# A change to a kernel

A Trainium2 kernel in raw Bass. Each change is traced through the code before it is run; then its result is given, and at the end why.

## The inputs

From the reference program:

~~~python
kernel_name = 'mk_prb_d4_jaxref_r8_775e81'
~~~

The reference program's inputs, by name, type and shape:

~~~text
L0_attn_inputs: float32 [16, 256, 128]
L0_attn_W_in: float32 [128, 512]
L0_attn_K_conv: float32 [4, 1, 256]
L0_attn_b_conv: float32 [256]
L0_attn_W_x: float32 [128, 96]
L0_attn_W_dt: float32 [64, 256]
L0_attn_b_dt: float32 [256]
L0_attn_A_log: float32 [256, 16]
L0_attn_D: float32 [256]
L0_attn_W_out: float32 [256, 128]
L0_attn_b_out: float32 [128]
L0_ffn_norm_weight: float32 [128]
L0_ffn_router_weight: float32 [16, 128]
L0_ffn_router_bias: float32 [16]
L0_ffn_fc1_weight: float32 [12, 512, 128]
L0_ffn_fc1_bias: float32 [12, 512]
L0_ffn_fc2_weight: float32 [12, 128, 512]
L0_ffn_fc2_bias: float32 [12, 128]
L0_ffn_constant_vectors: float32 [2, 128]
L1_attn_Wq: float32 [128, 128]
L1_attn_bq: float32 [128]
L1_attn_Wk: float32 [128, 128]
L1_attn_bk: float32 [128]
L1_attn_Wv: float32 [128, 128]
L1_attn_bv: float32 [128]
L1_attn_Wo: float32 [128, 128]
L1_attn_bo: float32 [128]
L1_ffn_w1: float32 [8, 352, 128]
L1_ffn_w2: float32 [8, 128, 352]
L1_ffn_w3: float32 [8, 352, 128]
L1_ffn_new_w1: float32 [1, 352, 128]
L1_ffn_new_w2: float32 [1, 128, 352]
L1_ffn_new_w3: float32 [1, 352, 128]
L1_ffn_gate_weight: float32 [8, 128]
L1_ffn_new_gate_weight: float32 [1, 128]
L1_ffn_gate_bias: float32 [1]
L2_attn_w_qkv: float32 [128, 384]
L2_attn_b_qkv: float32 [384]
L2_attn_a_q: float32 [8, 16]
L2_attn_b_q: float32 [16, 8]
L2_attn_a_v: float32 [8, 16]
L2_attn_b_v: float32 [16, 8]
L2_attn_w_proj: float32 [128, 128]
L2_attn_b_proj: float32 [128]
L2_ffn_ln_g: float32 [128]
L2_ffn_ln_b: float32 [128]
L2_ffn_attn_w: float32 [128, 128]
L2_ffn_attn_b: float32 [128]
L2_ffn_gate_w: float32 [128, 8]
L2_ffn_w1: float32 [8, 128, 512]
L2_ffn_b1: float32 [8, 512]
L2_ffn_w2: float32 [8, 512, 128]
L2_ffn_b2: float32 [8, 128]
L2_ffn_next_w: float32 [128, 128]
L2_ffn_next_b: float32 [128]
L3_attn_ln_g: float32 [128]
L3_attn_ln_b: float32 [128]
L3_attn_W_in: float32 [128, 640]
L3_attn_b_in: float32 [640]
L3_attn_W_out: float32 [256, 128]
L3_attn_b_out: float32 [128]
L3_attn_gamma_q: float32 [128]
L3_attn_beta_q: float32 [128]
L3_attn_gamma_k: float32 [128]
L3_attn_beta_k: float32 [128]
L3_ffn_wg: float32 [128, 8]
L3_ffn_w1: float32 [8, 128, 512]
L3_ffn_b1: float32 [8, 512]
L3_ffn_w2: float32 [8, 512, 128]
L3_ffn_b2: float32 [8, 128]
~~~

## The kernel

This version passes the check below. Parts that the changes do not touch are left out, as marked.

~~~python
from collections import namedtuple
from contextlib import ExitStack, contextmanager
import concourse.bass as bass
from concourse import mybir
F32 = mybir.dt.float32
BF16 = mybir.dt.bfloat16
I32 = mybir.dt.int32
ALU = mybir.AluOpType
ACT = mybir.ActivationFunctionType
AX_X = mybir.AxisListType.X
P = 128
D = 128
BATCH, T = 16, 256
N = BATCH * T
NT = N // P
QT = T // P
HEADS = 16
# ... lines 18 to 36 left out
class Chain:
    def __init__(self, eng, sem, base=0):
        self.eng, self.sem, self.base, self.n = eng, sem, base, 0
# ... lines 40 to 42 left out
    def wait(self):
        self.eng.wait_ge(self.sem, self.base + self.n)
# ... lines 45 to 48 left out
def section(nc, title, *names):
    sems = [nc.alloc_semaphore(f"{title}_{n}") for n in names]
    with ExitStack() as ctx:
        def sb(name, shape, dt=F32):
            return ctx.enter_context(nc.sbuf_tensor(f"{title}_{name}", shape, dt))
# ... lines 54 to 58 left out
def setup(nc, g, t, x_in):
    with section(nc, "setup", "filled", "consts") as s, nc.Block() as block:
        @block.sync
        def _(sp):
            n = NT // len(x_in)
            for i, arrived in enumerate(x_in):
                sp.dma_start(g.x[:, i * n:(i + 1) * n, :],
# ... lines 66 to 85 stand in the diff
    nc.gpsimd.tensor_copy(g.xn_row[:, :, WEIGHT], w).then_inc(marked, 1)
def normalise(nc, g, title, src, dst, dst_t, scale_col=None, bias_col=None, pool_job=None,
              router=None, n_exp=0, disp=None, arriving=(), router_scale=None, prefetch=None, second=None, raw=False,
              table=None, beside=None):
# ... lines 90 to 92 left out
    with section(nc, title, "cols_in", "stats_done", "aggr_done", "var_ready", "std_ready", "rstd_step", "xn_ready",
# ... lines 94 to 105 left out
        second_row = second is not None and second.row is not None
# ... lines 107 to 112 left out
        job = beside(s, s.sb) if beside else None
        groups = 2 * NT // G if beside else NT // G
        def row_bank(b):
            return 1 + b % (LB - 1)
        with nc.Block() as block:
# ... lines 118 to 248 left out
            def _(act):
# ... lines 250 to 263 left out
                for b in range(NT // G):
# ... lines 265 to 269 left out
                    if scale_col is not None:
                        nc.scalar.activation(to, g.ps[:, b % LB, :], ACT.Identity, scale=cols[:, 0:1],
                                             bias=cols[:, 1:2]).then_inc(s.t_ready, 1)
# ... lines 273 to 302 left out
def mamba_front(nc, g, t, u, gate_d, delta, bc_d, r, disp, ybuf, scattered, f):
    SHIFTS = ((1, 0), (0, -1), (2, 1), (3, 2))
    AT_COUNT, AT_SIGMOID = 3, 3
    CH = 512
    NCH = N // CH
    W = 2 * DS
    FROM, BESIDE = 6, 5
    GROUP, LAG = 8, 8
    with section(nc, "front", *ROUTE, "xz_ready", "gate_ready", "gate_out0", "gate_out1", "act_done", "biased",
# ... lines 312 to 315 left out
        consts = s.sb("consts", [P, 2, D])
# ... lines 317 to 323 left out
        with ExitStack() as early:
            job = routing(nc, g, s, lambda name, shape, dt=F32: early.enter_context(
                nc.sbuf_tensor(f"route0_{name}", shape, dt)), t, "route0", E0, 2, CAP0, FIRST_MLP0, r, banks=(4, 5),
# ... lines 327 to 335 left out
        def before(ch):
# ... lines 337 to 339 left out
        with nc.Block() as block:
# ... lines 341 to 481 left out
            def _(dve):
                def take(ch):
                    dve.wait_ge(s.dt_ready, ch + 1)
                    if ch >= 2:
                        dve.wait_ge(s.z_ready, ch - 1)
                        dve.wait_ge(bc_out[ch % 2], ch // 2 * 16)
                    nc.vector.tensor_copy(dtx[:, ch % 2], g.ps[:, dt_bank(ch), :]).then_inc(s.dtx_done, 1)
                    nc.vector.tensor_copy(bc[:, ch % 2], g.ps[0:W, bc_bank(ch), :]).then_inc(s.bc_done, 1)
# ... lines 490 to 535 left out
def mamba_scan(nc, g, t, u, gate_d, delta, bc_d, disp, ybuf, r, scattered, f):
# ... lines 537 to 546 left out
    TURN, UP, DOWN = 0, (1, 2, 4, 5), (6, 7)
# ... lines 548 to 550 left out
    NGRP = NT // GRP
# ... lines 552 to 557 left out
    with section(nc, "scan", *names, "skip_made", "zeroed", "du_ready", "bu_made",
# ... lines 559 to 578 left out
        rows_in, stored = s.sems[:NGRP], (s.stored0, s.stored1)
# ... lines 580 to 599 left out
        with nc.Block() as block:
# ... lines 601 to 807 left out
            def _(act):
# ... lines 809 to 821 left out
                def expert(q):
# ... lines 823 to 828 left out
                    for half in range(2):
# ... lines 830 to 837 left out
                        if e is not None:
                            act.wait_ge(s.h_ready, e * FC + direct + 1)
                            nc.scalar.activation(eht[:, direct, :], g.ps[:, EB, :], ACT.Gelu,
                                                 bias=ew[:, e % 2, B1 + direct:B1 + direct + 1]).then_inc(s.act_done, 1)
                            act.wait_ge(s.h_kept, 2 * e + half + 1)
                            nc.scalar.activation(eht[:, kept, :], eht[:, kept, :], ACT.Gelu,
                                                 bias=ew[:, e % 2, B1 + kept:B1 + kept + 1]).then_inc(s.act_done, 1)
# ... lines 845 to 873 left out
            def _(dve):
# ... lines 875 to 881 left out
                def product(q):
                    dve.wait_ge(s.scan_done, q + 1)
                    dve.wait_ge(c_in[q % HELD], (q // HELD + 1) * 16)
                    if q >= RING:
                        dve.wait_ge(s.sum_done, (q - RING + 1) * DC)
                    v.tensor_tensor(hc[:, q % RING], decays(q), c_rows[:, q % HELD, None, :].to_broadcast([P, DC, TT]),
                                    ALU.mult).then_inc(s.hc_ready, 1)
# ... lines 889 to 912 left out
def scatter(nc, pool, done, src, disp, r, top, tiles=range(NT)):
# ... lines 914 to 926 left out
def routing(nc, g, s, sb, t, title, n_exp, top, cap, first, r, banks=(1, 2), scale=None):
    E, K = n_exp, top
    LB, (POS, TOT) = 7, banks
    biased = title in ("route0", "route1")
    bias = r.bias if title == "route0" else sb("bias", [P, E])
# ... lines 932 to 965 left out
    def tensor(pe):
        pe.wait_ge(s.r_chosen, 1)
        ch = chosen[:].rearrange("p t e -> p (t e)")
        nc.tensor.matmul(g.ps[:, POS, 0:NT * E], g.before[:], ch, start=True, stop=True)
        nc.tensor.matmul(g.ps[:, TOT, 0:NT * E], g.ones_b[:], ch, start=True, stop=True).then_inc(s.r_pos, 1)
# ... lines 971 to 978 left out
    def vector(dve):
        vector_choice(dve)
        vector_place(dve)
# ... lines 982 to 1114 left out
    def tensor(pe):
        job.tensor(pe)
        mix.tensor(pe)
    def vector(dve):
        job.vector_choice(dve)
        mix.first(dve)
        job.vector_place(dve)
        mix.last(dve)
# ... lines 1123 to 1126 left out
def grouped(nc, g, s, sb, disp, ybuf, r, w13, w2):
# ... lines 1128 to 1136 left out
    stored = (s.stored0, s.stored1)
# ... lines 1138 to 1222 left out
    def vector(dve):
        def take(j):
            if j >= NJ:
                return
            dve.wait_ge(s.turned, j + 1)
            nc.vector.tensor_copy(xt[:, j % 2, :], g.ps[:, 4 * (j % 2), 0:P]).then_inc(s.xt_ready, 1)
        def gated(j):
            if j >= NJ:
                return
            p = j % 2
            dve.wait_ge(s.a_ready, j + 1)
            if j >= 2:
                dve.wait_ge(s.ht_turned, j - 1)
            nc.vector.tensor_tensor(h[:, p, :], g.ps[:, 4 * p + 2, 0:H1], a[:, p, :], ALU.mult).then_inc(s.h_ready, 1)
        def give(j):
            if j < 0:
                return
            p = j % 2
            dve.wait_ge(s.y_ready, j + 1)
            if j >= 2:
                dve.wait_ge(stored[p], j // 2 * 16)
            nc.vector.tensor_scalar(yo[:, p, :], g.ps[:, 4 * p, P:2 * P], xin[:, j % AHEAD1, WEIGHT:WEIGHT + 1], None,
                                    ALU.mult).then_inc(s.y_out, 1)
        take(0)
        take(1)
        gated(0)
        for j in range(NJ):
            give(j - 2)
            take(j + 2)
            gated(j + 1)
        give(NJ - 2)
        give(NJ - 1)
# ... lines 1255 to 1266 left out
def layer1(nc, g, t, m_out):
    with ExitStack() as c:
# ... lines 1269 to 1284 left out
        def prologue(loads, fill):
            with section(nc, "mixes", "mix_in0", "mix_in1") as mixes:
# ... lines 1287 to 1293 left out
                normalise(nc, g, "norm1", g.x, g.xn, g.xn_t, router=t["f1_gate"], n_exp=E1, disp=disp, prefetch=prefetch,
                          pool_job=pool_job, raw=True, table=ACT.Sigmoid,
                          beside=lambda s, sb: route_and_mix(nc, g, s, sb, t, r, k, mixes.sems, m_out, weights))
# ... lines 1297 to 1310 left out
def gated_and_experts(nc, g, t, out, disp, ybuf, r):
# ... lines 1312 to 1320 left out
    NGRP = NT // GRP
# ... lines 1322 to 1324 left out
    with section(nc, "gau", *ROUTE, *names, "w_in", "xs_ready", "turned", "xt_ready",
# ... lines 1326 to 1339 left out
        ex_in, ew_in, stored = (s.ex_in0, s.ex_in1, s.ex_in2), (s.ew_in0, s.ew_in1), (s.stored0, s.stored1)
# ... lines 1341 to 1378 left out
        with nc.Block() as block:
# ... lines 1380 to 1562 left out
            def _(act):
# ... lines 1564 to 1573 left out
                def take_turned(b):
# ... lines 1575 to 1579 left out
                    nc.scalar.activation(xt[:, b % 4], g.ps[:, turn_bank(b), 0:T], ACT.Identity, scale=ln_g[:],
                                         bias=ln_b[:]).then_inc(s.xt_ready, 1)
                def silu_uz(b):
# ... lines 1583 to 1591 left out
                    for c in range(EC):
                        ins = nc.scalar.activation(ut[:, b % 2, c, :], g.ps[:, U_BANK, c * T:(c + 1) * T], ACT.Silu,
                                                   bias=bu[:, c:c + 1])
# ... lines 1595 to 1602 left out
                def hidden(c, half):
# ... lines 1604 to 1608 left out
                    for f in (2 * half, 2 * half + 1):
                        act.wait_ge(s.h_ready, 4 * c + f + 1)
                        nc.scalar.activation(eht[:, c % 2, f, 0:n * P], g.ps[:, H_BANK + f % 2, 0:n * P], ACT.Relu,
                                             bias=ew[:, e % 2, B1 + f:B1 + f + 1]).then_inc(s.act_done, 1)
# ... lines 1613 to 1638 left out
            def _(dve):
# ... lines 1640 to 1691 left out
                def take_result(c):
# ... lines 1693 to 1696 left out
                    if c >= 2:
                        dve.wait_ge(stored[c % 2], landed(c % 2, c // 2))
# ... lines 1699 to 1711 left out
                for step in range(STEPS):
# ... lines 1713 to 1717 left out
                    elif j == 1:
                        make_qk(b + 1)
                        residual(b)
                    elif j == 2:
# ... lines 1722 to 1725 left out
                    take_result(c - 1)
                    for n in combined_at(step):
                        combine(n)
# ... lines 1729 to 1748 stand in the diff
                sp.wait_ge(stored[0], 32)
            if EARLY <= ch < EARLY + 4:
                early_load(sp, (ch - EARLY) // 2, (ch - EARLY) % 2)
    def chunk_stored(eng, ch):
        eng.wait_ge(stored[ch % PB], (ch // PB + 1) * 32)
# ... lines 1754 to 1822 stand in the diff
    return job
def attention(nc, g, title, prologue, project, wv, bv, wo, bo, q_parts, k_parts, causal, scale, moe=None, disp=None,
              ybuf=None, r=None, dense=None):
    PAIRS = HEADS // 2
    NP = BATCH * PAIRS
    NG = HEADS // 4
    LEAD = 12
# ... lines 1830 to 1833 left out
    W = 3 * P if causal else 2 * T
    LOADS = 12 * 16
    OT0, OT1, BACK, TURN, VALUES, OUT = 2, 3, 4, 5, 6, 7
    MISC = 7
    O_BANK = 6
    FILLS = BUFS + 3
    MID = (6 if moe else 4) * PAIRS
    GRP = 4
# ... lines 1842 to 1847 stand in the diff
                  "y_ready", "y_out", "stored0", "stored1", "combined"]
    if dense:
        names += ["fc_in", "fw_in0", "fw_in1", "f_r2", "f_sqrt", "f_xs", "f_turned", "f_x2", "f_att", "f_xa", "f_up", "f_act",
                  "f_y", "f_yt", "f_z", "f_zb", "f_zg", "f_added"]
    with section(nc, title, *names, *PROJECT, "w_in", "filled", "ones_set", "consts", "biased", "qk_in0", "qk_in1", "qk_in2", "qk_in3",
                 "mx_in0", "mx_in1", "m_ready", "m_taken", "m_step", "nm_ready", "turned_nm", "mt_ready",
# ... lines 1854 to 1859 left out
        qs = s.sb("qs", [P, BUFS, PAIRS, T], BF16)
        ks = s.sb("ks", [P, BUFS, PAIRS, T], BF16)
        vx = s.sb("vx", [P, 2, QT, HEADS, P // 4])
        mb = s.sb("mb", [P, 2, PAIRS, 2 * (3 if causal else 2)])
        if causal:
# ... lines 1865 to 1868 left out
        mx_in = (s.mx_in0, s.mx_in1)
# ... lines 1870 to 1872 left out
        def weights(sp):
            for i in range(2):
                sp.dma_start(p_w[:, i, :], project[2 * i]).then_inc(s.p_w_in, 16)
                sp.dma_start(p_b[:, i:i + 1], project[2 * i + 1]).then_inc(s.p_w_in, 16)
            for dst, src in ((bo_s, bo), (wv_s, wv), (wo_s, wo), (bv_s, bv)):
                sp.dma_start(dst[:], src).then_inc(s.w_in, 16)
        def load_half(sp, b, half):
            tok, p, at = slice(b * T, (b + 1) * T), b % BUFS, half * HR
            for row, n in ((0, 3), (3, 2), (5, 1)):
                sp.dma_start(qs[at + row * HD:at + (row + n) * HD, p], q_parts[
                    0:n, :, tok].rearrange("a (d g j) t -> g (a d) j t", g=2, j=PAIRS)[half]).then_inc(qk_in[p], 16)
                sp.dma_start(ks[at + row * HD:at + (row + n) * HD, p], k_parts[
                    3 - n:3, :, tok].rearrange("a (d g j) t -> g (a d) j t", g=2, j=PAIRS)[half]).then_inc(qk_in[p], 16)
        def early_load(sp, b, half):
            sp.wait_ge(s.filled, FILLS)
            load_half(sp, b, half)
        def fill(pool):
            for p in range(BUFS):
                nc.gpsimd.memset(ks[:, p], -1.0).then_inc(s.filled, 1)
            nc.gpsimd.memset(mb[:], 0.0).then_inc(s.filled, 1)
            for p in range(2):
                nc.gpsimd.memset(vx[:, p], 0.0).then_inc(s.filled, 1)
            n_consts = 0
            if causal:
                for c in (half_eye, ahead_k, ahead_q):
                    nc.gpsimd.memset(c[:], 0.0).then_inc(s.consts, 1)
                n_consts += 3
                pool.wait_ge(s.consts, 3)
                for at in (0, HR):
                    for h in range(2):
                        e, k, q = (c[at:at + HR, h, :] for c in (half_eye, ahead_k, ahead_q))
                        nc.gpsimd.affine_select(out=e, in_=e, compare_op=ALU.not_equal, fill=1.0, base=h * HR,
                                                pattern=[[-1, P]], channel_multiplier=1).then_inc(s.consts, 1)
                        nc.gpsimd.affine_select(out=k, in_=k, compare_op=ALU.is_ge, fill=-1e30, base=h * HR,
                                                pattern=[[-1, P]], channel_multiplier=1).then_inc(s.consts, 1)
                        nc.gpsimd.affine_select(out=q, in_=q, compare_op=ALU.is_ge, fill=-1e30, base=-h * HR,
                                                pattern=[[1, P]], channel_multiplier=-1).then_inc(s.consts, 1)
                        n_consts += 3
                pool.wait_ge(s.consts, n_consts)
            pool.wait_ge(s.filled, FILLS)
# ... lines 1913 to 1924 stand in the diff
        on = s.sb("on", [P, QT, D])
        on_t = s.sb("on_t", [P, T])
        if moe:
            gb = s.sb("gb", [P, NT, D])
            result_rows = (g.xn, gb)
            job = moe(s, s.sb)
# ... lines 1931 to 1937 stand in the diff
        def top(eng, b):
            eng.wait_ge(s.mt_ready, b + 1)
            for half in range(2):
                eng.dma_start(qs[half * HR + KR:half * HR + KM, b % BUFS],
                              mt[half * 2 * PAIRS:(half + 1) * 2 * PAIRS, b % 2, :]).then_inc(mx_in[b % 2], 16)
        with nc.Block() as block:
            @block.sync
            def _(sp):
                def load(b):
                    if b % 2 == 0:
                        parts.chunk_stored(sp, b // 2)
# ... lines 1949 to 1960 stand in the diff
                        load(b + BUFS)
                    if moe and (b + 1) * PAIRS == MID:
                        job.first_tokens(sp)
                    if (moe or dense) and (b + 1) * PAIRS == MID:
                        job.sync(sp)
            @block.gpsimd
            def _(pool):
# ... lines 1968 to 1979 left out
                def add_results(n, j, piece):
# ... lines 1981 to 1986 left out
                    else:
                        pool.wait_ge(s.paired, 2 * n + h + 1)
                        if j < FIRST_GRP:
                            pool.wait_ge(s.out_done, 2 * j + h + 1)
                        nc.gpsimd.tensor_tensor(g.x[:, tiles, :], g.x[:, tiles, :], result_rows[0][:, tiles, :],
# ... lines 1992 to 1998 stand in the diff
                    job.gpsimd(pool)
                if moe:
                    for n in range(2 * NT):
# ... lines 2002 to 2008 stand in the diff
                                pool.wait_ge(s.p_ready, 2 * (i - NCH - LEAD // 3) + 1)
                        if tile == 0:
                            mark(k)
                        if n == 2 * NCH:
# ... lines 2013 to 2016 left out
                        if 2 * NCH <= n < 2 * NCH + NT:
                            add_bias(n - 2 * NCH)
# ... lines 2019 to 2022 left out
                    for n, j in enumerate(order):
                        for piece in range(4):
                            pool.wait_ge(s.p_ready, MID + 3 + 8 * n + 2 * piece)
                            if piece == 0 and n + 1 < NGRP:
                                load_results(order[n + 1])
# ... lines 2028 to 2036 stand in the diff
                    if j == 0:
# ... lines 2038 to 2044 stand in the diff
                        for half in range(2):
                            rows_of = slice(half * HR, half * HR + KR)
                            ins = nc.tensor.matmul(g.ps[:, 2 * m_slot(i) + half, lo:hi],
                                                   qs[rows_of, p, j, q * P:(q + 1) * P], ks[rows_of, p, j, 0:hi - lo],
                                                   start=True, stop=not causal)
                        if causal:
# ... lines 2051 to 2057 left out
                def scores(i):
                    b, j = divmod(i, PAIRS)
                    p = b % BUFS
                    if j == 0:
                        pe.wait_ge(mx_in[b % 2], (b // 2 + 1) * 32)
                    if i + LEAD - 2 < NP:
                        pe.wait_ge(s.m_taken, i + LEAD - 1)
                    else:
                        pe.wait_ge(s.p_ready, i - 2)
                    for k in range(QT):
                        q0 = k * P if causal else 0
                        for half in range(2):
                            rows_of = slice(half * HR, half * HR + KM)
                            ins = nc.tensor.matmul(g.ps[:, 2 * s_slot(i) + half, k * T:k * T + T - q0],
                                                   ks[rows_of, p, j, k * P:(k + 1) * P], qs[rows_of, p, j, q0:T],
                                                   start=True, stop=not causal)
# ... lines 2074 to 2099 left out
                def turn_outputs(b, q):
                    pe.wait_ge(s.o_taken, (b + 1) * NG)
                    if q == 0:
                        pe.wait_ge(s.vx_ready, min(b + 2, BATCH))
# ... lines 2104 to 2111 left out
                def turn_back(b):
                    pe.wait_ge(s.n_done, 2 * b + 2)
                    for q in range(QT):
                        ins = nc.tensor.transpose(g.ps[:, MISC, q * P:(q + 1) * P], on[:, q, :], g.ident[:])
                    ins.then_inc(s.back_turned, 1)
                def turn_maximum(b):
                    pe.wait_ge(s.nm_ready, b + 1)
                    if b >= 2:
                        pe.wait_ge(s.back_done, b - 1)
                    elif b == 1:
                        pe.wait_ge(s.vx_ready, 1)
                    for q in range(QT):
                        ins = nc.tensor.matmul(g.ps[0:4 * PAIRS, MISC, q * P:(q + 1) * P],
                                               m2[:, q].rearrange("p g a j -> p (g a j)"), g.ident_b[:],
                                               start=True, stop=True)
                    ins.then_inc(s.turned_nm, 1)
                def project_values(b):
                    pe.wait_ge(s.mt_ready, b + 1)
                    for k in range(QT):
                        at = b * T + k * P
                        ins = nc.tensor.matmul(g.ps[:, MISC, k * D:(k + 1) * D], g.xn_t[:, at:at + P], wv_s[:],
                                               start=True, stop=True)
                    ins.then_inc(s.v_ready, 1)
                def project_out(b):
                    pe.wait_ge(s.back_done, b + 1)
                    pe.wait_ge(s.vx_ready, min(b + 3, BATCH))
                    for q in range(QT):
# ... lines 2139 to 2144 stand in the diff
                        pe.wait_ge(s.m_taken, MID + LEAD)
                        pe.wait_ge(s.p_ready, MID)
                        pe.wait_ge(s.o_taken, MID // 2 - 1)
                        pe.wait_ge(s.out_done, MID // PAIRS - 1)
# ... lines 2149 to 2155 stand in the diff
                    if b >= 1 and j in (OT0, OT1):
# ... lines 2157 to 2163 stand in the diff
                    if b >= 1 and j == OUT:
                        project_out(b - 1)
            @block.scalar
            def _(act):
                if dense:
                    job.root(act)
                parts.scalar(act)
# ... lines 2171 to 2178 left out
                def take_outputs(gi):
                    act.wait_ge(s.pv_done, gi + 1)
                    nc.scalar.copy(ot[:, gi // NG % 2, gi % NG, :], g.ps[:, O_BANK, 0:T]).then_inc(s.o_taken, 1)
                for step in steps:
                    b, j = divmod(step, PAIRS)
                    if 4 <= step <= NP + 2 and step % 2 == 0:
                        take_outputs(step // 2 - 2)
                    if (moe or dense) and step == MID:
                        job.scalar(act)
                        nc.scalar.preload_act_table(ACT.Exp)
                    if 0 <= step < NP:
                        exponent(step)
                    if b >= 1 and j == BACK:
                        act.wait_ge(s.back_turned, b)
                        nc.scalar.copy(on_t[:], g.ps[:, MISC, 0:T]).then_inc(s.back_done, 1)
                    if 0 <= b + 1 < BATCH and j == TURN:
                        act.wait_ge(s.turned_nm, b + 2)
                        if b >= 1:
                            act.wait_ge(mx_in[(b + 1) % 2], (b - 1) // 2 * 32 + 32)
                        nc.scalar.copy(mt[:, (b + 1) % 2, :], g.ps[0:4 * PAIRS, MISC, 0:T]).then_inc(s.mt_ready, 1)
                        if b == -1:
                            top(act, 0)
                            parts.all_stored(act)
            @block.vector
            def _(dve):
                v = nc.vector
# ... lines 2205 to 2211 stand in the diff
                    at = 2 * m_slot(i)
                    if causal:
                        v.tensor_reduce(mb[:, b % 2, j, :].rearrange("p (g n) -> p g n", g=2),
                                        g.ps[:, at:at + 2, 0:W].rearrange("p g (n k) -> p g n k", k=P),
                                        AX_X, ALU.max).then_inc(s.m_taken, 1)
                    else:
                        v.tensor_reduce(mb[:, b % 2, j, :],
                                        g.ps[:, at:at + 2, :].rearrange("p g (n k) -> p (g n) k", k=T),
                                        AX_X, ALU.max).then_inc(s.m_taken, 1)
                def split_maximum(b):
                    c = Chain(dve, s.m_step, b * (3 if causal else 1))
                    dve.wait_ge(s.m_taken, (b + 1) * PAIRS)
# ... lines 2224 to 2226 left out
                    if causal:
# ... lines 2228 to 2230 left out
                    c.step(v.tensor_copy(m2[:, :, :, 0, :], found.rearrange("p j g n -> p n g j")))
                    v.tensor_tensor(m2[:, :, :, 1, :], found.rearrange("p j g n -> p n g j"), m2[:, :, :, 0, :],
                                    ALU.subtract).then_inc(s.nm_ready, 1)
                def normal(b, q):
                    dve.wait_ge(s.ot_turned, 2 * b + q + 1)
                    if b >= 1:
                        dve.wait_ge(s.back_turned, b)
                    o = g.ps[:, MISC, :].rearrange("p (h i) -> p h i", i=P // 4)
                    v.reciprocal(rc[:, q, :], o[:, :, HD]).then_inc(s.r_step, 1)
# ... lines 2240 to 2245 stand in the diff
                        job.factor(dve)
# ... lines 2247 to 2253 stand in the diff
                    if b >= 1 and j in (OT0, OT1):
                        normal(b - 1, j - OT0)
                    if 0 <= b + 1 < BATCH and j == VALUES:
# ... lines 2257 to 2261 left out
                    if b >= 1 and j == OUT:
# ... lines 2263 to 2266 left out
                        if dense and step >= MID:
# ... lines 2268 to 2286 left out
def lora_mix(nc, g, s, sb, k, in_done, out):
# ... lines 2288 to 2292 left out
    def product(pe):
        for i in range(2):
            pe.wait_ge(in_done[i], 80)
            for c in range(2):
                ins = nc.tensor.matmul(g.ps[:, Q, i * P:(i + 1) * P], a[:, i, c, :], bb[:, i, c, :], start=(c == 0),
                                       stop=(c == 1))
            ins.then_inc(s.m_product, 1)
    def tensor(pe):
        for i in range(2):
            pe.wait_ge(s.m_mixed, i + 1)
            nc.tensor.matmul(g.ps[:, weights[i], 0:P], w[:, i, :], mix[:, i, :], start=True, stop=True)
            if i == 0:
                ins = nc.tensor.matmul(g.ps[:, B_BANK, 0:1], mix[:, 0, :], bi[:, 0:1], start=True, stop=True)
            else:
                ins = nc.tensor.matmul(g.ps[:, B_BANK, P:2 * P], bi[:, 1:2].to_broadcast([P, P]), mix[:, 1, :],
                                       start=True, stop=True)
            ins.then_inc(s.m_both, 1)
# ... lines 2310 to 2314 left out
    def last(dve):
        dve.wait_ge(s.m_both, 2)
        nc.vector.tensor_copy(out.wq[:], g.ps[:, QW, 0:P]).then_inc(s.m_taken, 1)
        nc.vector.tensor_copy(out.bq[:], g.ps[:, B_BANK, 0:1]).then_inc(s.m_taken, 1)
        nc.vector.tensor_copy(out.wv[:], g.ps[:, VW, 0:P]).then_inc(s.m_taken, 1)
# ... lines 2320 to 2322 left out
    job.products, job.tensor, job.first, job.last = product, tensor, first, last
    return job
def attn2(nc, g, t, m):
# ... lines 2326 to 2329 left out
    attention(nc, g, "att2", prologue, (m.wq[:], m.bq[:], t["a2_wk"], t["a2_bk"]), m.wv[:], m.bv[:], t["a2_wo"],
              t["a2_bo"].to_broadcast([P, D]), qp, kp, False, HD ** -0.5,
              dense=lambda s, sb: dense_experts(nc, g, s, sb, t))
def dense_experts(nc, g, s, sb, t):
# ... lines 2334 to 2444 left out
    def scalar(act):
        nc.scalar.preload_act_table(ACT.Gelu)
        act.wait_ge(s.fc_in, 96)
        def take_turned(e):
# ... lines 2449 to 2453 left out
            nc.scalar.activation(x2[:, e % 2], g.ps[:, T_BANK, :], ACT.Identity, scale=ln_g[:],
                                 bias=ln_b[:]).then_inc(s.f_x2, 1)
        def gelu(e, half):
            if e >= 1 and half == 0:
                act.wait_ge(s.f_y, e)
            for f in (2 * half, 2 * half + 1):
                act.wait_ge(s.f_up, e * FC + f + 1)
                nc.scalar.activation(ht[:, f, :], g.ps[:, H_BANK + f, :], ACT.Gelu,
                                     bias=w[:, e % 2, B1 + f:B1 + f + 1]).then_inc(s.f_act, 1)
# ... lines 2463 to 2477 left out
    def vector(dve):
        v = nc.vector
        def residual(e):
            if e >= E2:
                return
            dve.wait_ge(s.f_att, e + 1)
            if e >= 2:
                dve.wait_ge(s.f_up, (e - 1) * FC)
            v.scalar_tensor_tensor(out=xa[:, e % 2].rearrange("p (m t) -> p m t", m=MB),
                                   in0=g.ps[:, A_BANK, :].rearrange("p (m t) -> p m t", m=MB), scalar=ab[:, 0:1],
                                   in1=run_of(g.xn_t[:], e), op0=ALU.add, op1=ALU.add).then_inc(s.f_xa, 1)
        def result(e):
            dve.wait_ge(s.f_y, e + 1)
            if e >= 1:
                dve.wait_ge(s.f_z, e)
            v.tensor_scalar(yt[:], g.ps[:, Y_BANK, :], w[:, e % 2, B2:B2 + 1], None, ALU.add).then_inc(s.f_yt, 1)
        def following(e):
            if e < 0:
                return
            dve.wait_ge(s.f_z, e + 1)
            if e >= 1:
                dve.wait_ge(s.f_zg, e)
            v.tensor_tensor(zb[:].rearrange("p (k d) -> p k d", d=D),
                            g.ps[:, Z_BANK, :].rearrange("p (k d) -> p k d", d=D),
                            nb[:, None, :].to_broadcast([P, CT, D]), ALU.add).then_inc(s.f_zb, 1)
        def add(e):
            if e < 0:
                return
            dve.wait_ge(s.f_zg, e + 1)
            xs_e = g.x[:].rearrange("p (m t) d -> p m t d", m=MB)[:, :, 2 * e:2 * e + 2, :]
            v.tensor_tensor(xs_e, xs_e, z[:].rearrange("p (m t d) -> p m t d", m=MB, d=D),
                            ALU.add).then_inc(s.f_added, 1)
        residual(0)
        for e in range(E2):
            residual(e + 1)
            following(e - 1)
            result(e)
            add(e - 1)
        following(E2 - 1)
        add(E2 - 1)
# ... lines 2518 to 2521 left out
def layer0(nc, g, t, x_in):
    with ExitStack() as l:
# ... lines 2524 to 2537 left out
        r.bias = l.enter_context(nc.sbuf_tensor("router_bias0", [P, E0], F32))
# ... lines 2539 to 2545 left out
        with ExitStack() as c:
# ... lines 2547 to 2549 left out
            def weights(sp):
                sp.dma_start(r.bias[:], t["f0_router_b"].to_broadcast([P, E0])).then_inc(m.bias_in, 16)
# ... lines 2552 to 2554 left out
            def pool_job(pool, done):
# ... lines 2556 to 2559 left out
            normalise(nc, g, "norm0", g.x, g.xn, g.xn_t, arriving=x_in, router=t["f0_router"], n_exp=E0,
# ... lines 2561 to 2564 left out
def program(nc, t, out):
    with ExitStack() as ctx:
        def sb(name, shape, dt=F32):
            return ctx.enter_context(nc.sbuf_tensor(name, shape, dt))
        g = Names()
        g.ps = ctx.enter_context(nc.psum_tensor("banks", [P, 8, 512], F32))
        g.x = sb("x_tok", [P, NT, D])
        g.xn_row = sb("xn_tok", [P, NT, ROW])
        g.xn = g.xn_row[:, :, 0:D]
# ... lines 2574 to 2579 stand in the diff
        g.zeros = sb("zeros", [P, 512])
        g.blank = sb("blank_rows", [P, BLANKS, ROW])
        g.mv = sb("norm_mv", [P, NT, 2])
# ... lines 2583 to 2681 left out
~~~

## The check

Each version is built for the chip and then run in the instruction-level simulator with its race detector on. The run must end, and the outputs must be finite and agree with the reference within bounds. A version can fail by a data race, a semaphore race, a deadlock, NaN or inf, wrong values, a read of memory that it has not written, or a refusal by the build. The simulator fills memory that was never written with NaN and refuses most reads of bytes that still belong to an earlier tile.

## Change 1, to the kernel above

~~~diff
--- before.py
+++ after.py
@@ -66,20 +66,20 @@
                              t["x"].rearrange("(t p) d -> p t d", p=P)[:, i * n:(i + 1) * n, :]).then_inc(arrived, 16)
         @block.gpsimd
         def _(pool):
-            for b, v in ((g.ident, 0.0), (g.ident_b, 0.0), (g.ones_b, 1.0), (g.before, 0.0),
+            for b, v in ((g.ident, 0.0), (g.ident_b, 0.0), (g.neg_b, 0.0), (g.ones_b, 1.0), (g.before, 0.0),
                          (g.ones_row, 1.0), (g.zeros, 0.0)):
                 nc.gpsimd.memset(b[:], v).then_inc(s.filled, 1)
             nc.gpsimd.memset(g.blank[:], 0.0).then_inc(s.filled, 1)
             nc.gpsimd.memset(g.xn_row[:, :, D:ROW], 0.0).then_inc(s.filled, 1)
-            pool.wait_ge(s.filled, 8)
+            pool.wait_ge(s.filled, 9)
             nc.gpsimd.iota(g.blank[:, :, ID].bitcast(I32), pattern=[[0, BLANKS]], base=2 * N, channel_multiplier=0,
                            allow_small_or_imprecise_dtypes=True).then_inc(s.consts, 1)
-            for b in (g.ident, g.ident_b):
-                nc.gpsimd.affine_select(out=b[:], in_=b[:], compare_op=ALU.not_equal, fill=1.0, base=0,
+            for b, v in ((g.ident, 1.0), (g.ident_b, 1.0), (g.neg_b, -1.0)):
+                nc.gpsimd.affine_select(out=b[:], in_=b[:], compare_op=ALU.not_equal, fill=v, base=0,
                                         pattern=[[-1, P]], channel_multiplier=1).then_inc(s.consts, 1)
             nc.gpsimd.affine_select(out=g.before[:], in_=g.before[:], compare_op=ALU.is_ge, fill=1.0, base=0,
                                     pattern=[[-1, P]], channel_multiplier=1).then_inc(s.consts, 1)
-            pool.wait_ge(s.consts, 4)
+            pool.wait_ge(s.consts, 5)
 def mark_rows(nc, g, marked, k, w):
     nc.gpsimd.iota(g.xn_row[:, :, ID].bitcast(I32), pattern=[[P, NT]], base=k * N, channel_multiplier=1,
                    allow_small_or_imprecise_dtypes=True).then_inc(marked, 1)
@@ -1729,20 +1729,22 @@
                 for n in range(NGRP):
                     if combine_step(n) >= STEPS:
                         combine(n)
-PROJECT = ("p_w_in", "p_mm", "p_yq", "p_yk", "p_high", "p_rem", "p_mid", "p_low", "p_stored0", "p_stored1", "p_stored2",
+PROJECT = ("p_w_in", "p_yq", "p_yk", "p_high_q", "p_high_k", "p_rem_q", "p_rem_k", "p_mid_q", "p_mid_k", "p_last_q",
+           "p_last_k", "p_low_q", "p_low_k", "p_stored0", "p_stored1", "p_stored2",
            "p_stored3")
 def projections(nc, g, s, sb, w, b, q_parts, k_parts, early_load):
     CH = 512
     NCH = N // CH
-    EARLY, PB = 2, 4
-    y = sb("p_y", [P, 2, 2, CH])
-    rem = sb("p_rem", [P, 2, 2, CH])
+    EARLY, PB, BANKS = 1, 4, 3
     parts = sb("p_parts", [P, PB, 6, CH], BF16)
     stored = (s.p_stored0, s.p_stored1, s.p_stored2, s.p_stored3)
+    HIGH, MID, LOW = (0, 5), (1, 4), (2, 3)
+    def bank(ch, m):
+        return g.ps[:, 2 * (ch % BANKS) + m, :]
     def sync(sp):
         for ch in range(NCH):
-            sp.wait_ge(s.p_low, ch + 1)
-            for m, out in ((0, q_parts), (1, k_parts)):
+            for m, out, low in ((0, q_parts, s.p_low_q), (1, k_parts, s.p_low_k)):
+                sp.wait_ge(low, ch + 1)
                 sp.dma_start(out[:, :, ch * CH:(ch + 1) * CH].rearrange("a r t -> r a t"),
                              parts[:, ch % PB, 3 * m:3 * m + 3]).then_inc(stored[ch % PB], 16)
             if ch == EARLY:
@@ -1754,69 +1756,66 @@
     def all_stored(eng):
         for ch in range(NCH - PB, NCH):
             chunk_stored(eng, ch)
-    def tensor(pe):
+    def tensor(pe, beside):
+        def product(ch, m):
+            if not 0 <= ch < NCH:
+                return
+            if ch >= BANKS:
+                pe.wait_ge((s.p_low_q, s.p_low_k)[m], ch - BANKS + 1)
+            nc.tensor.matmul(bank(ch, m), w[:, m, :], g.xn_t[:, ch * CH:(ch + 1) * CH], start=True,
+                             stop=True).then_inc((s.p_yq, s.p_yk)[m], 1)
+        def subtract_high(ch):
+            if not 0 <= ch < NCH:
+                return
+            for m, high, left in ((0, s.p_high_q, s.p_rem_q), (1, s.p_high_k, s.p_rem_k)):
+                pe.wait_ge(high, ch + 1)
+                nc.tensor.matmul(bank(ch, m), g.neg_b[:], parts[:, ch % PB, HIGH[m]], start=False,
+                                 stop=True, skip_group_check=True).then_inc(left, 1)
+        def subtract_mid(ch):
+            if not 0 <= ch < NCH:
+                return
+            for m, mid, left in ((0, s.p_mid_q, s.p_last_q), (1, s.p_mid_k, s.p_last_k)):
+                pe.wait_ge(mid, ch + 1)
+                nc.tensor.matmul(bank(ch, m), g.neg_b[:], parts[:, ch % PB, MID[m]], start=False,
+                                 stop=True, skip_group_check=True).then_inc(left, 1)
         pe.wait_ge(s.p_w_in, 64)
-        for ch in range(NCH):
-            if ch >= 2:
-                pe.wait_ge(s.p_yq, ch - 1)
-                pe.wait_ge(s.p_yk, ch - 1)
-            for m in range(2):
-                ins = nc.tensor.matmul(g.ps[:, 2 * (ch % 2) + m, :], w[:, m, :], g.xn_t[:, ch * CH:(ch + 1) * CH],
-                                       start=True, stop=True)
-            ins.then_inc(s.p_mm, 1)
-        pe.wait_ge(s.p_yq, NCH)
-        pe.wait_ge(s.p_yk, NCH)
-    def vector(dve):
+        for ch in range(NCH + 2):
+            product(ch, 0)
+            subtract_mid(ch - 2)
+            product(ch, 1)
+            subtract_high(ch - 1)
+            if ch >= NCH - 1:
+                beside(ch - NCH + 1)
+        pe.wait_ge(s.p_low_q, NCH)
+        pe.wait_ge(s.p_low_k, NCH)
+    def vector(dve, beside):
+        def take(ch, ready, part, done):
+            if not 0 <= ch < NCH:
+                return
+            dve.wait_ge(ready, ch + 1)
+            if part is HIGH and ch >= PB:
+                dve.wait_ge(stored[ch % PB], ch // PB * 32)
+            nc.vector.tensor_scalar(parts[:, ch % PB, part[0]], bank(ch, 0), b[:, 0:1], None, ALU.add).then_inc(done, 1)
         dve.wait_ge(s.p_w_in, 64)
-        def take(ch):
-            dve.wait_ge(s.p_mm, ch + 1)
-            if ch >= 2:
-                dve.wait_ge(s.p_rem, ch - 1)
-                dve.wait_ge(s.p_high, ch - 1)
-            nc.vector.tensor_scalar(y[:, ch % 2, 0, :], g.ps[:, 2 * (ch % 2), :], b[:, 0:1], None,
-                                    ALU.add).then_inc(s.p_yq, 1)
-        def remainder(ch):
-            dve.wait_ge(s.p_high, ch + 1)
-            if ch >= 2:
-                dve.wait_ge(s.p_low, ch - 1)
-            nc.vector.tensor_tensor(rem[:, ch % 2], y[:, ch % 2], parts[:, ch % PB, 0:6:5],
-                                    ALU.subtract).then_inc(s.p_rem, 1)
-        def low(ch):
-            dve.wait_ge(s.p_mid, ch + 1)
-            nc.vector.tensor_tensor(parts[:, ch % PB, 2:4], rem[:, ch % 2], parts[:, ch % PB, 1:5:3],
-                                    ALU.subtract).then_inc(s.p_low, 1)
-        take(0)
-        for ch in range(NCH):
-            if ch + 1 < NCH:
-                take(ch + 1)
-            remainder(ch)
-            if ch >= 1:
-                low(ch - 1)
-        low(NCH - 1)
+        for ch in range(NCH + 2):
+            take(ch, s.p_yq, HIGH, s.p_high_q)
+            take(ch - 2, s.p_last_q, LOW, s.p_low_q)
+            take(ch - 1, s.p_rem_q, MID, s.p_mid_q)
+            if ch >= NCH - 1:
+                beside(ch - NCH + 1)
     def scalar(act):
+        def take(ch, ready, part, done):
+            if not 0 <= ch < NCH:
+                return
+            act.wait_ge(ready, ch + 1)
+            if part is HIGH and ch >= PB:
+                act.wait_ge(stored[ch % PB], ch // PB * 32)
+            nc.scalar.activation(parts[:, ch % PB, part[1]], bank(ch, 1), ACT.Identity, bias=b[:, 1:2]).then_inc(done, 1)
         act.wait_ge(s.p_w_in, 64)
-        def take(ch):
-            act.wait_ge(s.p_mm, ch + 1)
-            if ch >= 2:
-                act.wait_ge(s.p_rem, ch - 1)
-            nc.scalar.activation(y[:, ch % 2, 1, :], g.ps[:, 2 * (ch % 2) + 1, :], ACT.Identity,
-                                 bias=b[:, 1:2]).then_inc(s.p_yk, 1)
-        def high(ch):
-            act.wait_ge(s.p_yq, ch + 1)
-            act.wait_ge(s.p_yk, ch + 1)
-            if ch >= PB:
-                act.wait_ge(stored[ch % PB], ch // PB * 32)
-            nc.scalar.copy(parts[:, ch % PB, 0:6:5], y[:, ch % 2]).then_inc(s.p_high, 1)
-        def middle(ch):
-            act.wait_ge(s.p_rem, ch + 1)
-            nc.scalar.copy(parts[:, ch % PB, 1:5:3], rem[:, ch % 2]).then_inc(s.p_mid, 1)
-        take(0)
-        high(0)
-        for ch in range(NCH):
-            if ch + 1 < NCH:
-                take(ch + 1)
-                high(ch + 1)
-            middle(ch)
+        for ch in range(NCH + 2):
+            take(ch - 2, s.p_last_k, LOW, s.p_low_k)
+            take(ch, s.p_yk, HIGH, s.p_high_k)
+            take(ch - 1, s.p_rem_k, MID, s.p_mid_k)
     job = Names()
     job.sync, job.tensor, job.vector, job.scalar = sync, tensor, vector, scalar
     job.chunk_stored, job.all_stored = chunk_stored, all_stored
@@ -1842,6 +1841,7 @@
     NGRP = NT // GRP
     FIRST_GRP = MID // PAIRS // 2
     NCH = N // 512
+    BESIDE = 3
     names = [f"gathered{j}" for j in range(NGRP)]
     if moe:
         names += [f"x_in{j}" for j in range(AHEAD1)] + ["marked", "paired", "turned", "xt_ready", "ab_ready", "a_ready", "h_ready", "ht_turned", "ht_ready",
@@ -1913,12 +1913,12 @@
             nc.gpsimd.memset(vx[:, :, :, :, HD:HD + 1], 1.0).then_inc(s.ones_set, 1)
             pool.wait_ge(s.ones_set, 1)
         prologue(weights, fill)
+        m = s.sb("m", [P, PAIRS, 2, QT])
+        m2 = s.sb("m2", [P, QT, 2, 2, PAIRS], BF16)
+        mt = s.sb("mt", [4 * PAIRS, 2, T], BF16)
         with ExitStack() as early:
             parts = projections(nc, g, s, lambda name, shape, dt=F32: early.enter_context(
                 nc.sbuf_tensor(f"{title}_{name}", shape, dt)), p_w, p_b, q_parts, k_parts, early_load)
-        m = s.sb("m", [P, PAIRS, 2, QT])
-        m2 = s.sb("m2", [P, QT, 2, 2, PAIRS], BF16)
-        mt = s.sb("mt", [4 * PAIRS, 2, T], BF16)
         pr = s.sb("pr", [P, RING, 2, W])
         ot = s.sb("ot", [P, 2, NG, T])
         rc = s.sb("rc", [P, 2, HEADS])
@@ -1931,7 +1931,7 @@
         if dense:
             job = dense(s, s.sb)
         def m_slot(i):
-            return (2 * (i - LEAD) + 1) % 3
+            return 3 if i < BESIDE else (2 * (i - LEAD) + 1) % 3
         def s_slot(i):
             return 2 * i % 3
         steps = range(-LEAD, NP + PAIRS)
@@ -1949,12 +1949,13 @@
                     for half in range(2):
                         load_half(sp, b, half)
                 parts.sync(sp)
+                sp.wait_ge(mx_in[0], 32)
                 load(2)
                 for b in range(BATCH - 1):
                     top(sp, b + 1)
                     if b == 0:
                         load(3)
-                    if b == 1 and dense:
+                    if b == 2 and dense:
                         job.weights(sp)
                     if b + BUFS < BATCH:
                         sp.wait_ge(s.s_ready, (b + 1) * PAIRS)
@@ -1992,7 +1993,7 @@
                                                 ALU.add).then_inc(s.combined, 1)
                 if dense:
                     pool.wait_ge(s.w_in, 64)
-                    pool.wait_ge(s.p_low, NCH)
+                    pool.wait_ge(s.p_low_q, NCH)
                     for i in range(0, NT, 2):
                         nc.gpsimd.tensor_tensor(g.x[:, i:i + 2, :], g.x[:, i:i + 2, :],
                                                 bo_s[:, None, :].to_broadcast([P, 2, D]), ALU.add).then_inc(s.biased, 2)
@@ -2002,7 +2003,7 @@
                         i, (k, tile) = n // 2, divmod(n, NT)
                         if n % 2 == 0:
                             if 1 <= i < NCH:
-                                pool.wait_ge(s.p_low, i)
+                                pool.wait_ge(s.p_low_q, i)
                             elif NCH <= i < NCH + LEAD // 3:
                                 pool.wait_ge(s.m_taken, 3 * (i - NCH + 1))
                             elif i >= NCH + LEAD // 3:
@@ -2028,9 +2029,6 @@
                             add_results(n, j, piece)
             @block.tensor
             def _(pe):
-                parts.tensor(pe)
-                if causal:
-                    pe.wait_ge(s.consts, 15)
                 def maximum(i):
                     b, j = divmod(i, PAIRS)
                     p, step = b % BUFS, i - LEAD
@@ -2038,7 +2036,9 @@
                         pe.wait_ge(qk_in[p], (b // BUFS + 1) * LOADS)
                     if step >= 1:
                         pe.wait_ge(s.p_ready, step)
-                    elif i >= 3:
+                    elif 1 <= i < BESIDE:
+                        pe.wait_ge(s.m_taken, i)
+                    elif i >= 3 + BESIDE:
                         pe.wait_ge(s.m_taken, i - 2)
                     for q in range(QT):
                         lo, hi = ((0, P), (P, 3 * P))[q] if causal else (q * T, (q + 1) * T)
@@ -2139,6 +2139,9 @@
                         ins = nc.tensor.matmul(g.ps[:, MISC, q * D:(q + 1) * D], on_t[:, q * P:(q + 1) * P], wo_s[:],
                                                start=True, stop=True)
                     ins.then_inc(s.out_ready, 1)
+                if causal:
+                    pe.wait_ge(s.consts, 15)
+                parts.tensor(pe, maximum)
                 for step in steps:
                     b, j = divmod(step, PAIRS)
                     if (moe or dense) and step == MID:
@@ -2149,7 +2152,9 @@
                         job.tensor(pe)
                     if 0 <= step < NP:
                         scores(step)
-                    if step + LEAD < NP:
+                    if step + LEAD == PAIRS:
+                        turn_maximum(0)
+                    if BESIDE <= step + LEAD < NP:
                         maximum(step + LEAD)
                     if 2 <= step <= NP + 1:
                         values(step // 2 - 1, step % 2)
@@ -2157,7 +2162,7 @@
                         turn_outputs(b - 1, j - OT0)
                     if b >= 1 and j == BACK:
                         turn_back(b - 1)
-                    if 0 <= b + 1 < BATCH and j == TURN:
+                    if 1 <= b + 1 < BATCH and j == TURN:
                         turn_maximum(b + 1)
                     if 0 <= b + 1 < BATCH and j == VALUES:
                         project_values(b + 1)
@@ -2205,7 +2210,6 @@
                 if dense:
                     job.variance(dve)
                 dve.wait_ge(s.w_in, 64)
-                parts.vector(dve)
                 def reduce(i):
                     b, j = divmod(i, PAIRS)
                     dve.wait_ge(s.m_ready, i + 1)
@@ -2240,6 +2244,7 @@
                     dve.wait_ge(s.r_step, 2 * b + q + 1)
                     v.tensor_tensor(on[:, q, :].rearrange("p (h d) -> p h d", d=HD), o[:, :, 0:HD],
                                     rc[:, q, :, None].to_broadcast([P, HEADS, HD]), ALU.mult).then_inc(s.n_done, 1)
+                parts.vector(dve, reduce)
                 for step in steps:
                     b, j = divmod(step, PAIRS)
                     if dense and step == 0:
@@ -2247,7 +2252,7 @@
                     if (moe or dense) and step == MID:
                         dve.wait_ge(s.out_done, MID // PAIRS - 1)
                         job.vector(dve)
-                    if step + LEAD < NP:
+                    if BESIDE <= step + LEAD < NP:
                         reduce(step + LEAD)
                         if (step + LEAD) % PAIRS == PAIRS - 1:
                             split_maximum((step + LEAD) // PAIRS)
@@ -2574,6 +2579,7 @@
         g.xn_t = sb("xn_t", [P, N])
         g.ident = sb("ident", [P, P])
         g.ident_b = sb("ident_b", [P, P], BF16)
+        g.neg_b = sb("neg_b", [P, P], BF16)
         g.ones_b = sb("ones_b", [P, P], BF16)
         g.before = sb("before", [P, P], BF16)
         g.ones_row = sb("ones_row", [1, P])
~~~

### Trace

**Step 1, the hunks in order.**
- setup: memsets `g.neg_b`, turns it into a diagonal of -1.0; `filled` count 8 to 9, `consts` 4 to 5.
- PROJECT: `p_mm`, `p_high`, `p_rem`, `p_mid`, `p_low` go; per-q and per-k semaphores and `p_last_*` come.
- `projections`: `y` and `rem` go; EARLY becomes 1; three bank pairs (banks 0 to 5); remainders are formed in PSUM by PE with `g.neg_b`; q is on DVE, k on ACT.
- `attention`: BESIDE = 3; `m`, `m2`, `mt` allocated before `early`; `m_slot` gives 3 (banks 6, 7) for i < 3.
- sync: waits `mx_in[0]` for 32 before `load(2)`; `job.weights` moves to b == 2.
- pool: two `p_low` waits become `p_low_q`.
- tensor: `parts.tensor(pe, maximum)` follows the definitions; new `m_taken` waits; `turn_maximum(0)` moves to step -4.
- vector: `parts.vector(dve, reduce)` moves; the loop reduces from i = 3.
- program: `neg_b`, [128, 128] BF16, 256 bytes per partition.

**Step 2, setup counts.** The list now has seven buffers, plus `blank` and the `xn_row` tail: 9, as `pool.wait_ge(s.filled, 9)` asks. `consts`: iota 1, three selects, `before` 1, giving 5. `neg_b` is zeroed before the select reads it, and the wait on 9 lies between. The fill is -1.0 where the partition equals the column, so `neg_b.T @ part` is -part.

**Step 3, accumulation onto the product.** Does `start=False` add or overwrite? `product(ch, m)` runs `start=True` over all 512 columns and 128 partitions of its bank, which sets every written-bit. The Trainium skill's PSUM page says another start in the same bank and quadrant would clear them. The next start in that bank is `product(ch + 3, m)`, which waits `p_low_*` for ch + 1. q and k use different banks, and `maximum(0..2)` uses banks 6 and 7. So the two subtractions add. Operands are bf16 in SBUF on both sides with an fp32 PSUM output, which is legal.

**Step 4, values.** high = bf16(bank + bias); the bank becomes bank - high; mid = bf16(bank - high + bias); low is the same after mid. Their sum approximates bank + bias to fp32 order, as before. Part indices: q 0, 1, 2 and k 5, 4, 3. The removed code wrote `0:6:5`, `1:5:3` and `2:4`, the same layout. The stores take `3 * m:3 * m + 3`, unchanged.

**Step 5, does the three-engine loop stall?** Trip 0: products 0; DVE and ACT take HIGH(0). Trip 1: product(1, 0), product(1, 1), then `subtract_high(0)` on `p_high_*` 1; DVE does HIGH(1), then MID(0) on `p_rem_q` 1. Trip 2: product(2, 0), `subtract_mid(0)` on mid 1, produced in trip 1. DVE does HIGH(2), LOW(0); ACT does LOW(0), HIGH(2), MID(1). Trip 3: product(3, 0) waits `p_low_q` 1, from DVE trip 2, whose `p_last_q` came from PE trip 2.
ACT puts LOW(ch-2) first, which needs only `subtract_mid(ch-2)` of PE trip ch; that needs MID(ch-2) from trip ch-1 on both engines. No backward edge appears.
Trip 4: HIGH(4) waits `stored[0]` 32, from chunk 0's stores, which sp issues after low(0), done in trip 2. HIGH(7) needs chunk 3, low in trip 5. Trips 8 and 9 only drain.

**Step 6, hazards on banks and parts.** Each PE write to a bank follows the reader's increment (high, mid, low); each read follows the PE increment. DVE reads only even banks, ACT only odd. HIGH(ch) overwrites slot ch % 4 after the count that includes both earlier stores; PE's reads of that slot precede low through `p_last_*`. Can chunk 5's store help satisfy an earlier `stored[1]` wait of 32? Its store follows HIGH(5), which itself waited for that 32, so the count is unambiguous.

**Step 7, early loads.** At ch = 1 sp waits `stored[0]` 32, then loads batch 0's first half, with the remaining halves at ch 2, 3, 4. Batches 0 and 1 cover tokens 0 to 511, exactly chunk 0. Six DMAs per half, twelve in all, reach LOADS = 192.

**Step 8, the work beside the projection.** NCH = 8, so `beside` runs at ch 7, 8, 9 with i = 0, 1, 2 on both engines. `maximum(1)` waits `m_taken` 1, after `reduce(0)` of DVE trip 7. `maximum(2)` waits 2; `reduce(1)` follows MID(7), which needs `subtract_high(7)` of PE trip 8, issued before `maximum(1)`. `reduce(0)` needs `qk_in[0]`, which needs low(0..2), long done. No cycle. The constants wait of 15 was moved ahead of this use.

**Step 9, handover of slots.** i = 3, 4, 5 take slots 1, 0, 2 without a wait; the closing `p_low_q` and `p_low_k` waits for 8 free banks 0 to 5. i = 6 takes slot 1 after `m_taken` 4, so `reduce(3)` is over. `scores(0)` uses slot 0 after `m_taken` 11, covering i = 10, the last user of slot 0. `scores(1)` uses slot 2 after 12, covering i = 11.

**Step 10, bank 7.** `turn_maximum(0)` waits `nm_ready` 1; `split_maximum(0)` waits `m_taken` 8, so `reduce(2)` has left bank 7. `maximum(7)` was issued one step earlier, so this ends. `project_values(0)` at step -2 waits `mt_ready` 1. The later condition `1 <= b + 1` avoids a second call.

**Step 11, memory shared with the freed early tensors.** Before, `y`, `rem`, `parts` took 8 + 8 + 24 KiB, with `m`, `m2`, `mt` (1.25 KiB) later overlaid on them. Now those three stand alone and 24 KiB follows; later tensors keep their offsets, and the overlaid region shrinks from [0, 40) to [1.25, 25.25) KiB. Nothing outside the old region is newly shared. Is `pr` or `ot` written while a store DMA reads `parts`? ACT writes them from step 0 on, after `parts.all_stored(act)` at step -3, which waits 64 on all four semaphores. `m` and `m2`, written at step -5 before that wait, are out of the overlay. Closed by the move.

**Step 12, sync.** `mx_in[0]` reaches 32 from `top(act, 0)`, which depends only on batch 0. `load(2)` is first needed by `maximum(16)` at step 4. `job.weights` at b == 2 follows `mt_ready` 4, at PE step 21, before MID = 32, where `job.tensor` and `job.scalar` begin. `job.factor` at step 0 already preceded the old place of those loads.

**Step 13, removed names.** The printed pool waits are renamed; in those places they only pace work on `g.x` and rows. Left-out lines cannot be checked for old names. Five more semaphores and 256 bytes are small growths; a total cannot be formed.

**Step 14, forecast.** No fault was found. The riskiest new access is the accumulation into the product's bank, closed by `product` waiting `p_low_*` for `ch - BANKS + 1` and by the separate banks of `maximum`. Residual doubt lies in left-out lines and SBUF space elsewhere. The version is expected to pass.

Verdict before the run: it passes the check (chance of passing: 83 in 100).

### Result

The version passed the check.

## Why change 1 passed

A near version failed with a data race:

~~~text
RaceCondition: Single-core race (core 0)
WRITE(att1_m) without proper synchronization with prior op READ(att1_p_parts) that updates att1_p_stored0 to 48, but this WRITE only waited on att1_p_stored0 >= 32 since its last clear or decrement (48 increments before that are not counted). The prior op is SDMA packets on HWDGE queue of SP (qSPDynamicHW) engines 0,1,2,3,4,5,6,7,8,9,10,11,12,13,14,15 (#400 on engine 0).
[cut]
~~~

From that version to this one:

~~~diff
--- before.py
+++ after.py
@@ -1914,10 +1914,10 @@
             pool.wait_ge(s.ones_set, 1)
         prologue(weights, fill)
+        m = s.sb("m", [P, PAIRS, 2, QT])
+        m2 = s.sb("m2", [P, QT, 2, 2, PAIRS], BF16)
+        mt = s.sb("mt", [4 * PAIRS, 2, T], BF16)
         with ExitStack() as early:
             parts = projections(nc, g, s, lambda name, shape, dt=F32: early.enter_context(
                 nc.sbuf_tensor(f"{title}_{name}", shape, dt)), p_w, p_b, q_parts, k_parts, early_load)
-        m = s.sb("m", [P, PAIRS, 2, QT])
-        m2 = s.sb("m2", [P, QT, 2, 2, PAIRS], BF16)
-        mt = s.sb("mt", [4 * PAIRS, 2, T], BF16)
         pr = s.sb("pr", [P, RING, 2, W])
         ot = s.sb("ot", [P, 2, NG, T])
~~~

The place that could most easily have broken is SBUF reuse. `split_maximum(0)` runs on DVE at step -5, as it did before the change, while `parts.all_stored(act)` comes at step -3 and holds back ACT only. This version is safe because `m = s.sb("m", [P, PAIRS, 2, QT])`, `m2` and `mt` are allocated before `with ExitStack() as early:`, so they share no bytes with `parts`.

The near version allocates them after that block. With `y` and `rem` gone, `parts` is the first early tensor, so `att1_m` (128 bytes) lands on slot 0 of `att1_p_parts`, the q part that a store reads. That slot last holds chunk 4, whose q store raises `p_stored0` from 32 to 48. DVE had only waited for 32, in HIGH(4), as the message says: `only waited on att1_p_stored0 >= 32`. The line that writes `m` is left out; `split_maximum` is the likely place.

In the kernel before the change `m` also came after, but lay on `y`, 8 KiB used only by compute engines; `parts` began 16 KiB further on.

The rule: bytes freed by an `ExitStack` may be rewritten once the writing engine is ordered after a wait on the full count of the DMA reading them. It comes from the message; the Trainium skill agrees that only the full count proves completion.

On a chip. No chip run of this version is shown, and a pass in the simulator leaves that open.

The trace in hindsight. Step 11 decided it: it placed `m` and `m2` "written at step -5 before that wait" and found them outside the overlay. The near version's run confirms that hazard. Recounted: `m`, `m2`, `mt` take 128 + 128 + 1024 bytes, 1.25 KiB; `parts` 24 KiB; the closing waits ask 64 on each of four semaphores; `p_low_*`, slots and trips in steps 5 to 10 agree with the code.

Step 11's claim that ACT writes `pr` from step 0 rests on left-out lines of `exponent`, and step 13 could not see every use of the old names. The pass settles the doubt over left-out old names and over SBUF space.

To carry over. When a change removes scratch tensors from a scoped allocation, recompute which later tensors fall on the remaining ones, and check that the engine writing first is ordered after a wait for the full count of any DMA still reading there, its own wait or another engine's that its waits lead back to.
